# A change to a kernel

A Trainium2 kernel in raw Bass. Each change is traced through the code before it is run; then its result is given, and at the end why.

## The inputs

From the reference program:

~~~python
kernel_name = 'mk_decoder_postln_d1_seqx_r8_2ddfc9'
~~~

The reference program's inputs, by name, type and shape:

~~~text
x: float32 [16, 128, 256]
ctx_2048: float32 [16, 128, 256]
mask_Bx1xSxS_fk0: float32 [16, 1, 128, 128]
L0_attn_Wqkv: float32 [768, 256]
L0_attn_bqkv: float32 [768]
L0_attn_Wo: float32 [256, 256]
L0_attn_bo: float32 [256]
L0_xattn_Wq: float32 [256, 256]
L0_xattn_Wk: float32 [256, 256]
L0_xattn_Wv: float32 [256, 256]
L0_xattn_Wo: float32 [256, 256]
L0_xattn_gate: float32 [1, 32, 1, 1]
L0_ffn_wq: float32 [256, 2048]
L0_ffn_bq: float32 [2048]
L0_ffn_wk: float32 [256, 2048]
L0_ffn_bk: float32 [2048]
L0_ffn_wv: float32 [256, 2048]
L0_ffn_bv: float32 [2048]
L0_ffn_wo: float32 [2048, 256]
L0_ffn_bo: float32 [256]
L0_ffn_ln1_w: float32 [256]
L0_ffn_ln1_b: float32 [256]
L0_ffn_ln2_w: float32 [256]
L0_ffn_ln2_b: float32 [256]
L0_ffn_w_gate: float32 [256, 4]
L0_ffn_we1: float32 [4, 256, 256]
L0_ffn_be1: float32 [4, 256]
L0_ffn_we2: float32 [4, 256, 256]
L0_ffn_be2: float32 [4, 256]
~~~

## The kernel

This version passes the check below. Parts that the changes do not touch are left out, as marked.

~~~python
from contextlib import ExitStack
import numpy as np
import concourse.bass as bass
from concourse import mybir
F32 = mybir.dt.float32
F32R = mybir.dt.float32r
BF16 = mybir.dt.bfloat16
ALU = mybir.AluOpType
ACT = mybir.ActivationFunctionType
AX = mybir.AxisListType
EPS = 1e-5
FMAX = 3.4028234663852886e38
# ... lines 13 to 28 left out
def program(nc, I, out):
# ... lines 30 to 126 left out
    def bank2(n):
        return bank[(0 if n >= LAST_FIRST and (n - LAST_FIRST) % 4 < 2 else 2) + n % 2]
    def last_unit(g, kd):
        return 4 * g + 3 if g < 16 else NA + 16 * (g - 16) + 8 * kd + 7
    def out_group(g, kd):
        return g if g < 16 else 16 + 2 * (g - 16) + kd
    def v_xt(c, n):
        return c + 1 if c < 8 else 8 + 2 * (c - 8) + (1 if (n == 1) == (c == 8) else 2)
    def k_proj(c, ti):
        return 2 * c + ti if c < 8 else 16 + 3 * (c - 8) + ti
    def k_val(c, n, b):
        return 2 * c + b if c < 8 else 16 + 4 * (c - 8) + ((0, 2, 1, 3) if c < 10 else (0, 1, 2, 3))[2 * n + b]
    def is_masked(n):
        return n >= NA and unit(n)[2] == 0
    def adds_mask(n):
        return is_masked(n) and unit(n)[3] == 1
    def v_masked(n):
        u = n - NA
        return 4 * (u // 16) + u % 16 // 2 + 1
    def parts_ready(name, c):
        return name, 32 * (c - 7)
    def stack_left(i, k):
        p = 2 * JB[i] + (k != "q")
        return last_unit(p + 10 if p < 6 else p, 0)
    def stack_sem(L, b, k):
        if not L:
            return f"stack{b % 10}", 96 * (b // 10 + 1)
        p = 2 * JB[b % 5]
        used = 96 * (2 if p < 6 else 1) + 32
        return (f"stack{p + 1}", used + 96 * (b // 5 + 1)) if k == "a" else (f"stack{p}", used + 192 * (b // 5 + 1))
    def dw_sem(c, ti, b):
        k = "qka"[ti]
        if c == 0:
            return f"parts_{k}{b}", 16
        return f"parts_{k}{c % 2}", 32 * ((c - 8) // 2 + 1) if ti == 2 else 16 + 32 * ((c + 1) // 2)
    def shift_sem(g):
        return (f"shift_A{g % 4}", 16 * (g // 4 + 1)) if g < 16 else (f"shift_B{g % 2}", 32 * ((g - 16) // 2 + 1))
    def on_v(og, k):
        return 2 * og + k if og < 16 else 32 + 7 * ((og - 16) // 2) + 3 * (og % 2) + k
    def step0(c):
        return 8 * c if c < 8 else NA + 32 * (c - 8)
    def pair(n):
        return [n, n + 1] if n % 2 == 0 and NA <= n < NN else []
    def pass1_units(s):
        return [s] if 0 <= s < NA else pair(s)
    def pass2_units(s):
        return [s - 12] if 12 <= s < NA + 12 else pair(s - 26)
    def pv_units(s):
        return [s - 14] if 14 <= s < NA + 14 else pair(s - 30)
    STEPS = NN + 30 + 12
    AHEAD = 20
    LOAD_B, SPLIT_B = (14, 20, 27, 26), (20, 27)
    def bg0(c):
        return 8 * c - AHEAD if c < 9 else NA + 32 * (c - 9)
    def places(A, B8, B9, B):
        return {max(bg0(c) + r, -AHEAD): (c, k) for c in range(16)
                for k, r in enumerate(A if c < 8 else B8 if c == 8 else B9 if c == 9 else B)}
    xts = places((-1,), (-2, -4), (-2, 4), (-8, 8))
    projs = places((2, 6), (2, 6, 10), (0, 10, 13), (-4, 9, 13))
    masked = places((), (11,), (23,), (18,))
    clamps = {s - (6 if c < 10 else 7): c for s, (c, _) in masked.items()}
    mask_parts = [{s + k: c for s, c in clamps.items()} for k in (1, 2, 3, 4)]
    masks_out = {s + 5: c for s, c in clamps.items()}
    mask_turns = {s + (1 if c < 9 else 4 if c < 10 else 14): c for s, (c, _) in masked.items()}
    masks_t_out = {bg0(c) + (28 if c < 9 else 30 if c < 10 else 36): c for c in range(8, 16)}
    vals = places((3, 5), (0, 14, 8, 16), (19, 22, 20, 25), (6, 22, 26, 30))
    for c_ in range(3):
        del projs[bg0(c_) + 6]
        projs[bg0(c_) + 3] = (c_, 1)
    for c_ in range(1, 8):
        del xts[bg0(c_) - 1]
        xts[bg0(c_) - (4 if c_ < 2 else 7)] = (c_, 0)
    def after(A, B):
        return {s + (A if c < 9 else B): (c, ti) for s, (c, ti) in projs.items()}
    halves2, evacs, ropes, sums = after(0, 1), after(1, 2), after(2, 3), after(2, 5)
    splits = after(4, 7), after(6, 9)
    parts = after(7, 10)
    stacked = {}
    for s_, (c_, ti_) in after(9, 13).items():
        for b_, late in enumerate((0, (8, 7, 13)[ti_]) if c_ > 8 else (0, 0)):
            stacked.setdefault(s_ + late, []).append((c_, ti_, b_))
# ... lines 208 to 214 stand in the diff
        return 4 * g + 18 if g < 16 else NA + 16 * (g - 16) + 8 * kd + 37
    def to_step(g, kd):
        return end_step(g, kd) + (7 if 17 <= g < 31 and kd else 1)
    def wo_step(g):
        return to_step(g, 1) + (6 if g < 14 else 6 if g < 15 else 5 if g < 17 else 14 if g < 27 else 8 if g < 31 else 5)
    ends = {end_step(g, kd): (g, kd) for g in range(32) for kd in range(NK[g // 16])}
    tos = {to_step(g, kd): (g, kd) for g, kd in ends.values()}
    backs = {wo_step(g) - (2 if g == 14 else 4 if g == 15 else 3 if 16 <= g < 31 else 2): g for g in range(32)}
    shifts = {shift_step(g): g for g in range(32)}
    turned = {shift_step(g) + (2 if g < 17 else 4 if g < 31 else 2): g for g in range(32)}
    wos = {wo_step(g): g for g in range(32)}
    LOAD_W, LOAD_W2, LOAD_TABS, TURN, X_LOW, VALUES, LOAD_PAIR2 = 305, 330, 315, 319, 324, 352, 352
    NORMS = [303, 304, 306, 307, 310, 312, 313, 314]
    TURNED = [318, 319]
    HIGHS, LOWS = [308, 310, 342, 351], [322, 323, 351, 352]
    PROJECTIONS = {(0, 0): 326, (0, 1): 335, (1, 0): 341, (1, 1): 344}
    ROPES = {(0, 0): 328, (0, 1): 339, (1, 0): 342, (1, 1): 345}
    SCORES, MAXIMA = [352, 353], [355, 356]
    MASK_FIRST = 316
    def small_products(s):
        if s >= TURNED_FIRST:
            if s in vals:
                yield "v", vals[s][0], vals[s][1] // 2, vals[s][1] % 2
            yield from turned_products(s)
        if s in xts:
            yield ("xt",) + xts[s]
        if s in projs:
            yield ("pj",) + projs[s]
        if s in masked:
            yield "mt", masked[s][0]
        if s in mask_turns:
            yield "mp", mask_turns[s]
        if s < TURNED_FIRST:
            if s in vals:
                yield "v", vals[s][0], vals[s][1] // 2, vals[s][1] % 2
            yield from turned_products(s)
        if s in wos:
            yield "wo", wos[s]
        if s == TURN:
            yield "cx", 0
            yield "cx", 1
        for key, step in PROJECTIONS.items():
            if s == step:
                yield ("cp",) + key
    def turned_products(s):
        if s in turned:
            yield "sh", turned[s]
        if s in tos:
            yield "to", out_group(*tos[s])
        if s in backs:
            yield "tb", backs[s]
    CHANGE = range(70, 82)
    TURNED_FIRST = 87
    home = {}
    for s_ in range(-AHEAD, STEPS):
        for key in small_products(s_):
            home[key] = bank[5 + len(home) % 3] if s_ < 86 else bank[6 + len(home) % 2]
    def piece(L, n):
        return slice(n * 512, n * 512 + 512) if L else slice(n * 256, n * 256 + 256)
    def staged(L, n):
        two = lambda a: a.rearrange("p (a b) -> p a b", a=2)
        return two(WstB[n]) if L else two(WstA[n // 2])[:, :, n % 2 * 256:n % 2 * 256 + 256]
    def rope_buffers(c, ti):
        if c < 3 and ti == 1:
            return [T[:, :].rearrange("p (f s) -> p f s", f=2) for T in (PT[0], PT[2], PT[1], OTf)]
        return ab, tt[:, 0:2, :], tt[:, 2:4, :], y
    BY_DVE = (0, 1, 3, 5)
    FIRST = [divmod(k, 2) for k in BY_DVE]
    def by_pool(k):
        return k - sum(f < k for f in BY_DVE)
    def prior(k):
        return k - 2 if 2 <= k <= 6 else k - 1
    def rp(kr, k):
        return ("rp_first", 3 * BY_DVE.index(kr) + k) if kr in BY_DVE else ("rp_pool", 3 * by_pool(kr) + k)
    def sp(kp, k):
        return ("sp_first", kp + 2 * k - 1 if kp < 2 else kp + 1 + k) if kp in BY_DVE else ("sp_pool", 2 * by_pool(kp) + k)
    def spa(kp, part):
        return "sp_act", kp - kp % 2 + kp + 2 * part + 1 if kp < 6 else 2 * kp + part + 1
    def products_free(q, kr):
        if kr >= 2:
# ... lines 295 to 353 left out
    def pe_ab(e, steps):
# ... lines 355 to 420 left out
        def mask_by_rows(o, parts, b):
            for g in range(4):
                e.matmul(o[32 * g:32 * g + 32, :].rearrange("p (a b) -> p a b", a=4), pick[:, :],
                         parts[0:96, g, b, :].unsqueeze(1).to_broadcast([96, 4, 128]), start=True, stop=False, skip_group_check=True)
# ... lines 425 to 501 left out
        def pv(n):
# ... lines 503 to 516 left out
            for j, h in enumerate(hs):
# ... lines 518 to 960 left out
                q.wait_ge("z_dve", 16)
                q.wait_ge("rp_cos", 16)
            else:
                k = {(1, 0): 8, (1, 1): 6, (2, 0): 0, (2, 1): 2, (3, 0): 4}[b, n]
                for k in (k, k + 1):
                    q.wait_ge("pv_pe", last_unit(k + 10 if k < 6 else k, 0) + 1)
            k = 6 * (2 * b + n)
            vp = VPB[n][b].rearrange("p (t h) x -> p t h x", t=2)
            e.memset(VPB[n][b], 0.0).then_inc(sem("z_B"), 1)
            q.wait_ge("z_B", k + 1)
            for i in range(3):
                e.memset(vp[:, :, i:12:3, 24 + i:25 + i], 1.0).then_inc(sem("z_B"), 1)
            e.memset(vp[:, 0, 12:16, 24:27:2], 1.0).then_inc(sem("z_B"), 1)
            e.memset(vp[:, 1, 12:16, 25:27], 1.0).then_inc(sem("z_B"), 1)
        def add_adapter(g):
            q.wait_ge("on_dve", on_v(out_group(g, 1), 4))
            e.tensor_tensor(ON[:, :], ON[:, :], OS, ALU.add).then_inc(sem("n_pool"), 1)
        def mask_rest(c, part):
            q.wait_ge("mq_act", 2 * (c - 8) + part + 1)
            if part == 0:
                e.tensor_tensor(MR[:, :, :], MK[c % 2], MQ[:, 0, :, :], ALU.subtract).then_inc(sem("mq_pool"), 1)
            else:
                e.tensor_tensor(MQ[:, 2, :, :], MR[:, :, :], MQ[:, 1, :, :], ALU.subtract).then_inc(sem("mq_pool"), 1)
        def add_bias(g):
            q.wait_ge("ld_m", 48)
            q.wait_ge(f"ld_x{g // 2}", 16)
            q.wait_ge("xt_pe", g // 2 + 1)
            e.tensor_tensor(X[:, g, :], X[:, g, :], boA, ALU.add).then_inc(sem("xb_pool"), 1)
        def weights_low(n):
            q.wait_ge("w_act", n + 1)
            e.tensor_tensor(Wl[0][:, :, piece(0, n)], staged(0, n), Wh[0][:, :, piece(0, n)].bitcast(F32),
                            ALU.subtract).then_inc(sem("w_pool"), 1)
        if steps.start < 0:
            for i in range(10):
                e.memset(VPA[i], 0.0).then_inc(sem("z_A"), 1)
            q.wait_ge("z_A", 10)
            e.memset(VPOOL[:, 0:160, 16:17], 1.0).then_inc(sem("z_A"), 1)
        for s in steps:
            if s == 3 - AHEAD:
                weights_low(2)
            if s == 4 - AHEAD:
                weights_low(3)
            if s in INITS:
                init_values(*INITS[s])
            if s - 1 in ends and ends[s - 1][0] < 16:
                add_bias(ends[s - 1][0])
            if s - 2 in tos and tos[s - 2][1]:
                add_adapter(tos[s - 2][0])
            for part in range(2):
                if s in mask_parts[2 * part + 1]:
                    mask_rest(mask_parts[2 * part + 1][s], part)
            for part in range(2):
                if s in splits[part] and splits[part][s] not in FIRST:
                    split(e, q, *splits[part][s], part)
            if s in ropes and ropes[s][1] < 2 and ropes[s] not in FIRST:
                rope(e, q, *ropes[s])
                if ropes[s][0] >= 9:
                    rope_cos(e, q, *ropes[s])
            if s in sums and sums[s][1] < 2 and sums[s] not in FIRST:
                rope_sum(e, q, *sums[s])
            if s in shifts and shifts[s] >= 16:
                shift_parts(e, q, shifts[s], "sh_pool")
            if s - 2 in wos:
                g = wos[s - 2]
                layernorm_power(e, q, g, "ln")
                if g >= 16:
                    layernorm_apply(e, q, X[:, g - 16, :], z[:, :], g, "ln").then_inc(sem("x_done"), 1)
            if s == NORMS[3] + 1:
                norm_pool(e, q, 0)
            if s in NORMS[4:]:
                norm_step(e, q, 0, NORMS.index(s))
            if s == X_LOW:
                for t in range(2):
                    xt_low(e, q, 0, t)
            if s in LOWS and s != LOWS[2]:
                split_low(e, q, LOWS.index(s))
            for (v, kq), step in ROPES.items():
                if s == step:
                    rope_sum_c(e, q, v, kq)
    def sp_ab(e, steps):
# ... lines 1041 to 1053 stand in the diff
            k = "qka"[ti]
            nd = ND[L]
            bl = 2 * (c % 8) + b
            nbuf = 5 if L else 10
            i3 = bl % nbuf
            q.wait_ge(*dw_sem(c, ti, b))
            if not L:
                q.wait_ge("w_dve", 2)
                q.wait_ge("w_pool", 2)
            if bl >= nbuf:
                q.wait_ge("pv_pe", last_unit(bl - nbuf + 16 * L, 1 if L and k != "k" else 0) + 1)
            elif L:
                q.wait_ge("pv_pe", stack_left(i3, k) + 1)
            T = {"q": QS[L], "k": KS[L], "a": AS}[k][i3]
            rows = DR[L][k][c % 2].rearrange("b (r c) -> b r c", c=NH[L] * 128)
            for hg in range(1 + L):
                row = 64 * hg
                for part, m, rep in ((0, 1, 3), (1, 1, 2), (2, 1, 1)) if k == "q" else ((0, 3, 1), (0, 2, 1), (0, 1, 1)):
                    sr = rows[b, part * nd:(part + m) * nd, hg * 2048:hg * 2048 + 2048]
                    n = sr.shape[0] * rep
                    if rep > 1:
                        sr = sr.unsqueeze(1).to_broadcast([nd, rep, 2048])
                    elif m > 1:
                        sr = sr.rearrange("(i d) x -> d i x", d=nd)
                    load(T[row:row + n, :, :], sr, stack_sem(L, bl, k)[0])
                    row += n
        def shift(g):
            L, b = divmod(g, 16)
            q.wait_ge("sh_act", g + 1)
            for hg in range(1 + L):
                row = 64 * hg + 48 if L else 96
                load(QS[L][b % (5 if L else 10)][row:row + 3 * NK[L], :, :], nmT[L][b % 2][:, hg, :], shift_sem(g)[0])
        def ones_rows(i):
            for k, T, r in (("k", KS[1], 0), ("a", AS, 3)):
                q.wait_ge("pv_pe", stack_left(i, k) + 1)
                for g in (48, 112):
                    load(T[i][g:g + 6, :, :], ot[r:r + 6, :], stack_sem(1, i, k)[0])
        def load_ctx(c):
            if c > 8:
                q.wait_ge("xt_pe", v_xt(c - 1, 1))
            load(CX[:, :, :], I["ctx"].rearrange("b p d -> p b d")[:, 2 * c - 16:2 * c - 14, :], "ld_cx")
        def mask_out(c):
            q.wait_ge("mq_pool", 2 * (c - 7))
            q.wait_ge("mp_in", 32 * (c - 8))
            load(mask_dram[0], MQ[:, :, :, :].rearrange("p j b k -> p (j b k)"), "mp_in")
        def mask_rows(c):
            q.wait_ge("mp_in", 32 * (c - 8) + 16)
            if c >= 10:
                q.wait_ge("s_pe", last_unit(2 * (c - 2) + 1, 0) + 1)
            load(MP[c % 2][:, :, :, :].rearrange("p g b k -> p g (b k)"), by_rows(mask_dram[0]), "mp_in")
        def mask_t_out(c):
            q.wait_ge("mt_act", 2 * (c - 7))
            q.wait_ge("mtp_in", 32 * (c - 8))
            load(mask_dram[1], MTQ[:, :, :, :].rearrange("p j b k -> p (j b k)"), "mtp_in")
        def mask_t_rows(c):
            q.wait_ge("mtp_in", 32 * (c - 8) + 16)
            if c >= 10:
                q.wait_ge("t_pe", last_unit(2 * (c - 2) + 1, 0) + 1)
            load(MTP[c % 2][:, :, :, :].rearrange("p g b k -> p g (b k)"), by_rows(mask_dram[1]), "mtp_in")
        def load_mask(c):
            if c >= 10:
                q.wait_ge("mq_pool", 2 * (c - 10) + 1)
                q.wait_ge("mt_pe", 2 * (c - 10) + 1)
            else:
                q.wait_ge("pv_pe", last_unit(6, 0) + 1)
            load(MK[c % 2], I["mask"].rearrange("b o p k -> p (b o) k")[:, 2 * c - 16:2 * c - 14, :], f"ld_mk{c % 2}")
        if steps.start < 0:
            def load_x(c):
                load(X[:, 2 * c:2 * c + 2, :], xv[:, 2 * c:2 * c + 2, :], f"ld_x{c}")
            def load_weights(L, n, name, columns):
                load((WstA, WstB)[L][n].rearrange("p (a b) -> p a b", a=2)[:, :, columns],
                     I["AB"[L] + "W"].rearrange("p (a b) -> p a b", a=2)[:, :, n * 512:n * 512 + 512][:, :, columns], name)
            load(ident[:, :], I["c_ident"], "ld_c")
            load_x(0)
            load_weights(0, 0, "ld_wA0", slice(0, 256))
            load_weights(0, 0, "ld_wA1", slice(256, 512))
            load(bcol[:, :], I["Abcol"], "ld_A")
            load(tabsA, I["Atabs"], "ld_A")
            load_weights(0, 1, "ld_wA2", slice(0, 512))
            load_x(1)
            load(boA, I["Abo"], "ld_m")
            load(causalTb[:, :], I["c_causalT"], "ld_m")
            load(causal[:, :], I["c_causal"], "ld_m")
            load_x(2)
            load_x(3)
            q.wait_ge("w_dve", 2)
            q.wait_ge("w_pool", 2)
            load(STK[96:99, :, :].rearrange("p (i s) x -> p i s x", s=32)[:, :, 16:32, :],
                 ot[0:3, :].rearrange("p (s x) -> p s x", x=128).unsqueeze(1).to_broadcast([3, 10, 16, 128]), "ones_A")
        def load_first(i):
            for n in range(2):
                load(flat[2 * i + n], I["CW"][i][:, n * 1024:n * 1024 + 1024], f"ld_W{2 * i + n}")
        for s in steps:
            if s - 4 in (46, 54, 62, 70, 78):
                ones_rows((46, 54, 62, 70, 78).index(s - 4))
            for c in range(8, 15):
                if s == bg0(c) + (10 if c == 8 else 11):
                    load_ctx(c + 1)
            for c in range(8, 16):
                if s == (max(bg0(c), 46) if c < 10 else bg0(c)):
                    load_mask(c)
            if s - 1 in turned:
                shift(turned[s - 1])
            for c, ti, b in stacked.get(s, ()):
                stack_in(c, ti, b)
            if s in masks_out:
                mask_out(masks_out[s])
            if s - 2 in masks_out:
                mask_rows(masks_out[s - 2])
            if s in masks_t_out:
                mask_t_out(masks_t_out[s])
# ... lines 1165 to 1171 stand in the diff
            if s in LOAD_B[:2]:
                n = LOAD_B.index(s)
                load_weights(1, n, f"ld_wB{n}", slice(0, 512))
            if s == LOAD_B[2]:
                load(tabsB[:, :, :], I["Btabs"], tabs_ready[1][0])
                load(gt[:, :], I["Bgate"], "ld_B")
                load(pick[:, :], I["c_pick"], "ld_B")
            if s == LOAD_B[3]:
                load_ctx(8)
            if s == LOAD_W:
                q.wait_ge(*LEFT[0])
                load_first(0)
            if s == LOAD_W2:
                q.wait_ge(*LEFT[2])
                load_first(1)
            if s == LOAD_TABS:
                load(wcol[:, :], I["Cwcol"], "ld_Cc")
                load(bcolC[:, :, :], I["Cbcol"], "ld_Cc")
                q.wait_ge(*LEFT[1])
                load(tabsC[:, :, :], I["Ctabs"], "ld_C")
            if s == LOAD_PAIR2:
                q.wait_ge(*DIVIDED)
                load_half(e, 4)
                q.wait_ge(*xt_ready(0))
                load_half(e, 5)
            if s - 4 in wos and wos[s - 4] >= 16:
                b = wos[s - 4] - 16
                q.wait_ge("x_done", b + 17)
                load(x2d[b], X[:, b, :], "saved")
    st_ab.close()
    LEFT = [("pv_pe", last_unit(g, 1) + 1) for g in (28, 29, 30, 31)]
    LEFT_11 = ("pv_pe", last_unit(27, 1) + 1)
    st_d = ExitStack()
    st_c = ExitStack()
    QK = [sb(f"C_QK{i}", [128, 2, 512], F32, st_d) for i in range(2)]
    CWh = [sb("C_Wh0", [128, 2048], F32R, st_d)]
    tabsC = sb("C_tabs", [128, 4, 128], F32, st_d)
    XF = [sb("C_XF", [128, 2, 512], F32, st_d)]
    XCh = [sb("C_XTh", [128, 2, 512], F32R, st_d)]
    XCl = [sb("C_XTl", [128, 2, 512], F32R, st_d)]
    XN = sb("C_XN", [128, 4, 256], F32, st_d)
    XN0 = f32_of(QS[1][1]).rearrange("p (b d) -> p b d", b=4)
    QK.append(sb("C_QK2", [128, 2, 512], F32, st_d))
    V = [None, sb("C_V1", [128, 4, 256], F32, st_d)]
    CWh.append(sb("C_Wh1", [128, 2048], F32R, st_d))
    CWl = {i: sb(f"C_Wl{i}", [128, 2048], F32R, st_d) for i in (1, 2)}
    wcol2 = sb("C_wcol2", [128, 4], F32, st_d)
    wg = sb("D_wg", [128, 2, 4], F32, st_d)
    b1 = sb("D_b1", [128, 4, 2], F32, st_d)
    lower = sb("D_lower", [128, 4, 4], F32, st_d)
    CWh += [sb(f"C_Wh{i}", [128, 2048], F32R, st_c) for i in range(2, 8)]
    for i in (6, 3, 4, 5):
        CWl[i] = sb(f"C_Wl{i}", [128, 2048], F32R, st_c)
    CWl[0] = sb("C_Wl0", [128, 2048], F32R, st_c)
    CWl[7] = sb("C_Wl7", [128, 2048], F32R, st_c)
    t1b = [sb(f"C_t1b{i}", [128, 512], F32, st_c) for i in range(2)]
    t2b = [sb(f"C_t2b{i}", [128, 512], F32, st_c) for i in range(2)]
    boC = sb("C_bo", [128, 256], F32, st_c)
    V[0] = sb("C_V0", [128, 4, 256], F32, st_c)
    Pt = [sb(f"C_P{i}", [128, 512], F32, st_c) for i in range(2)]
    PTC = sb("C_PT", [128, 512], F32, st_c)
    nmC = [sb(f"C_nm{i}", [128, 4], F32, st_c) for i in range(2)]
    smC = [sb(f"C_sm{i}", [128, 4], F32, st_c) for i in range(2)]
    rcC = [sb(f"C_rc{i}", [128, 4], F32, st_c) for i in range(2)]
    OCh = sb("C_OTh", [128, 512], F32R, st_c)
    OCl = sb("C_OTl", [128, 512], F32R, st_c)
    zC = sb("C_z", [128, 4, 256], F32, st_c)
    st_c.close()
    HH, HL = [None, None], [None, None]
    HH[0] = sb("D_HH0", [128, 8, 512], F32R, st_d)
    HL[0] = sb("D_HL0", [128, 8, 512], F32R, st_d)
    HH[1] = sb("D_HH1", [128, 8, 512], F32R, st_d)
    HL[1] = sb("D_HL1", [128, 8, 512], F32R, st_d)
    G = [sb(f"D_G{i}", [128, 512], F32, st_d) for i in range(2)]
    b2 = sb("D_b2", [128, 4, 256], F32, st_d)
    XF.append(sb("D_XF1", [128, 2, 512], F32, st_d))
    XCh.append(sb("D_XTh1", [128, 2, 512], F32R, st_d))
    XCl.append(sb("D_XTl1", [128, 2, 512], F32R, st_d))
    lg = sb("D_lg", [128, 4, 4], F32, st_d)
    nmx = sb("D_nmx", [128, 4], F32, st_d)
# ... lines 1252 to 2157 left out
~~~

## The check

Each version is built for the chip and then run in the instruction-level simulator with its race detector on. The run must end, and the outputs must be finite and agree with the reference within bounds. A version can fail by a data race, a semaphore race, a deadlock, NaN or inf, wrong values, a read of memory that it has not written, or a refusal by the build. The simulator fills memory that was never written with NaN and refuses most reads of bytes that still belong to an earlier tile.

## Change 1, to the kernel above

~~~diff
--- before.py
+++ after.py
@@ -208,7 +208,8 @@
     for s_ in [k for k, v in stacked.items() if v[0][0] < 3]:
         del stacked[s_]
     for c_ in range(3):
-        stacked[bg0(c_) + 12] = [(c_, 0, 0), (c_, 1, 0), (c_, 0, 1), (c_, 1, 1)]
+        for b_ in range(2):
+            stacked[bg0(c_) + (15 if c_ == 2 and b_ else 13 if c_ == 0 and b_ else 12)] = [(c_, 0, b_), (c_, 1, b_)]
     def shift_step(g):
         return 4 * g + 4 if g < 16 else NA + 16 * (g - 16) + 16 - (g == 31)
     def end_step(g, kd):
@@ -1041,13 +1042,13 @@
         q = Queue(e, sem)
         def load(dst, src, name):
             e.dma_start(dst, src).then_inc(sem(name), 16)
-        def parts_out(c, ti):
+        def parts_out(c, ti, blocks=(0, 1)):
             L = c // 8
             k = "qka"[ti]
             kp = k_proj(c, ti)
             q.wait_ge(*sp(kp, 2))
             wv = DR[L][k][c % 2][:, 0:3 * ND[L] * NH[L] * 128].rearrange("b (a p t) -> b p a t", a=6, p=128)
-            for b in range(2):
+            for b in blocks:
                 load(wv[b], PB[kp % 2][:, :, :, b * 128:b * 128 + 128].rearrange("p a f t -> p (a f) t"), dw_sem(c, ti, b)[0])
         def stack_in(c, ti, b):
             L = c // 8
@@ -1165,7 +1166,10 @@
             if s - 2 in masks_t_out:
                 mask_t_rows(masks_t_out[s - 2])
             if s in parts:
-                parts_out(*parts[s])
+                parts_out(*parts[s], (0, 1) if parts[s][0] else (0,))
+            if s == bg0(0) + 12:
+                for ti in range(2):
+                    parts_out(0, ti, (1,))
             for c in range(4, 8):
                 if s == 8 * c - 39:
                     load_x(c)
~~~

### Trace

1. Hunks, in order.
   - Hunk 1 alters the schedule dictionary `stacked` for c = 0..2. One list of four entries per c becomes an assignment per block b_, keyed by step. It decides which `stack_in` loads fill the `QS[0]`/`KS[0]` slots and raise `stack0..5`.
   - Hunk 2 gives `parts_out` a `blocks` argument. It touches the writes into `DR[0][k][c % 2]`, the reads of `PB[kp % 2]` and the `parts_*` semaphores.
   - Hunk 3 makes c = 0 send only block 0 at its `parts` step, and sends block 1 of both ti at step `bg0(0) + 12`.

2. The keys of hunk 1, with `bg0(c) = 8c - 20` for c < 9: bg0(0) = -20, bg0(1) = -12, bg0(2) = -4.
   - c=0: b_=0 gives offset 12, key -8. b_=1 gives offset 13, key -7.
   - c=2: b_=0 gives 12, key 8. b_=1 gives 15, key 11.
   - c=1: b_=0 gives 12, key 0. b_=1 matches neither `c_ == 2 and b_` nor `c_ == 0 and b_`, so it is again 12, key 0.

3. Do the two assignments for c=1 merge? The statement is `stacked[...] = [(c_, 0, b_), (c_, 1, b_)]`, a plain assignment and not the `setdefault(...).append` used above it. The second replaces the first. `stacked[0]` ends as [(1,0,1), (1,1,1)]; (1,0,0) and (1,1,0) are in no list. The old line had all four in key 0.

4. Can they survive under another key? The loop before deletes every key whose first entry has c < 3. The automatic entries for c=3 come from projections at 4+2 = 6 and 4+6 = 10, plus 9: keys 15 and 19. Those hold c=3 only. Keys -7 and 11 therefore overwrite nothing, and the lost pair has no second home.

5. What does the lost pair load? In `stack_in`, c=1, b=0 gives `bl = 2 * (c % 8) + b` = 2, `nbuf` 10, `i3` = 2. For each of q and k, `hg` runs once and three loads go out on `stack_sem(0, 2, k)[0]` = `stack2`, 16 each: 3·16·2 = 96. The returned threshold is `96 * (2 // 10 + 1)` = 96. So `stack2` should reach 96 for block 2, and now receives nothing for it.

6. Is there another source of `stack2` increments? The next block with b % 10 = 2 is bl = 12, from c=6, b=0. Its projections at 28+2 = 30 and 28+6 = 34 put it at steps 39 and 43. There `if bl >= nbuf` gives `q.wait_ge("pv_pe", last_unit(2, 0) + 1)`, which is 4·2+3+1 = 12. That requires the units of block 2 (8..11) to be finished. L=1 stacks begin later still, on the same sync stream; for bl%5 = 2 their names come from `2 * JB[...]`, whose values are left out. The ones rows use `ones_A`, and `shift` uses `shift_A2`; neither raises `stack2`.

7. Who consumes block 2? `pass1_units(s)` returns [s] for 0 <= s < NA, and `last_unit(2, 0)` = 11 puts block 2 at units 8..11, first used about step 8. The wait in the tensor stream is in left-out lines, but `stack_sem` exists to give that (name, value), and rows 0..95 of slot 2 of QS and KS have no other printed writer before then. With the wait, the tensor stream stands at `stack2 >= 96`. `pv_pe` cannot reach 12, and the sync stream later stops at step 39. That is a closed cycle. Without such a wait the matmul would read bytes never written, but then the kernel would have nothing ordering any stack load.

8. Hunks 2 and 3 for c=0: projections at -18 and -17 give `parts` at -11 and -10, where block 0 is sent. In step -8 the stream issues `stack_in(0, ti, 0)`, waiting on `dw_sem(0, ti, 0)` = `parts_q0`/`parts_k0` at 16, met by those sends. Block 1 goes out later in the same step, and `stack_in(0, ti, 1)` at -7 waits for `parts_q1`/`parts_k1` >= 16. Write precedes read, with a completion wait.

9. Counts afterwards: c=1 waits `parts_q1` at 16 + 32·1 = 48, which is 16 from c=0 block 1 plus 32 from c=1. c=2 waits `parts_q0` at 48 likewise. Nothing is lost there.

10. Is PB[0] overwritten while block 1 waits? kp=2 is projected at -10 and split at -6 and -3, while block 1 leaves in step -8. Step labels do not order different engines; the free check sits in left-out lines. `dw_sem(0, ti, 1)` keeps its name and value of 16, so a wait on it still covers the delayed send. Before its step loop the sync stream already needs `w_dve` and `w_pool` at 2; the Pool side comes at steps -17 and -16, before any such split. No printed cycle arises here.

11. Weighing: the split of `parts_out` holds in the printed lines. The duplicate key 0 for c=1 is certain on every schedule and drops all six loads of block 2. The forecast is that the tensor stream waits for ever on `stack2` at 96, with unwritten stack memory a distant second should the unseen wait be absent.

Verdict before the run: it deadlocks (chance of passing: 2 in 100).

### Result

The version deadlocked.

~~~text
DeadlockException: Deadlock detected!
simulate(): machine quiescent with 7 timeline(s) still parked — deadlock:
  Core 0: ACT waits for PE, PE waits for SP, SP waits for ACT.
  Core 0: ACT is stuck at I-2633 (Activation, kernel.py:842): v_pe (Sem220) is 7 and must be >= 8. PE I-9864 (Matmult, kernel.py:367) would add 1, but comes 16 instructions after I-9846, where PE is stuck; 40 more instructions would add to it.
  Core 0: PE is stuck at I-9846 (EventSemaphore, just before kernel.py:456): stack2 (Sem142) is 0 and must be >= 96. SP I-219 (DMACopy, kernel.py:1044) would add 16, but comes 73 instructions after I-124, where SP is stuck; 43 more instructions would add to it.
  Core 0: SP is stuck at I-124 (DMACopy, kernel.py:1044): sh_act (Sem124) is 1 and must be >= 2. ACT I-2638 (Activation, kernel.py:871) would add 1, but comes 3 instructions after I-2633, where ACT is stuck; 30 more instructions would add to it.
  Core 0: PL is stuck at I-1033 (EventSemaphore, just before kernel.py:328): rp_cos (Sem185) is 6 and must be >= 7. DVE I-5740 (TensorTensor, kernel.py:306) would add 1, but comes 7 instructions after I-5728, where DVE is stuck; 25 more instructions would add to it.
  Core 0: DVE is stuck at I-5728 (TensorReduce, kernel.py:647): s_pe (Sem155) is 8 and must be >= 9. PE I-9851 (Matmult, kernel.py:463) would add 1, but comes 5 instructions after I-9846, where PE is stuck; 311 more instructions would add to it.
~~~

## Trying a fix

Step 3 found it: c=1 assigns key 0 twice. Step 5's missing 96 is `stack2`, at 0 before PE I-9846; SP stops at I-124 on `sh_act` 1 of 2, before step 6's later block. Both entries must accumulate, block 0 first.

~~~diff
--- before.py
+++ after.py
@@ -210,5 +210,5 @@
     for c_ in range(3):
         for b_ in range(2):
-            stacked[bg0(c_) + (15 if c_ == 2 and b_ else 13 if c_ == 0 and b_ else 12)] = [(c_, 0, b_), (c_, 1, b_)]
+            stacked.setdefault(bg0(c_) + (15 if c_ == 2 and b_ else 13 if c_ == 0 and b_ else 12), []).extend([(c_, 0, b_), (c_, 1, b_)])
     def shift_step(g):
         return 4 * g + 4 if g < 16 else NA + 16 * (g - 16) + 16 - (g == 31)
~~~

Key 0 now holds all four entries of c=1 in their old order, so `stack2` receives its six increments of 16. Keys -8, -7, 8 and 11 keep the lists that the change meant. The remaining risk is the delayed block 1 of `PB[0]` and the shift at step 11 ahead of block 5's loads. Block 5 is first used at step 20, and the `parts_*` counts are unchanged, so passing is likely. Chance of passing: 88 in 100.

The patched version passed the check.

The run confirms that restoring both entries of key 0 cures the fault; it was not on a chip. By the code, the patch adds no wait beyond those in the restored loads. The delayed second block and the split of `parts_out` stay, so nothing of the change is given up. The printed lines show no other colliding key. The pass does not prove each hunk alone. The try's "SP stops at I-124" agrees with `shift(1)` at step 11, before the loads of step 39.

## Why change 1 failed

A wait for at least a count is never met when the loads that make up the count are not issued and every other load that would raise the semaphore comes behind a stream which that wait holds up. The rule comes from the code and the message. Before the change, each c had one assignment with all four entries, so no key was assigned twice. A chip would hang too; the Trainium skill, in "Debugging Trainium Hangs", names unsatisfiable semaphore waits as a cause (not run).

The trace in hindsight. Step 3 decided it. Three details are false. Step 7 has the cycle close through `pv_pe`, "the sync stream later stops at step 39"; it stops at step 11, in `shift(1)`, so the cycle runs through ACT. Step 6 says "The ones rows use `ones_A`"; that holds for the load before the loop, while `ones_rows` loads on `stack_sem(1, i, k)[0]`, though first at step 50. Step 10 says "split at -6 and -3"; `after(6, 9)` gives -4.

Step 7 leaned on a left-out wait, which the message confirms. Step 10's free check is also left out; the patched version keeps the delayed send and passed.

To carry over. When a change replaces one dictionary entry by assignments in a loop with computed keys, evaluate every key and look for two that are equal. Then compare the surviving loads with the semaphore value their consumer awaits.
